# A change to a kernel

A Trainium2 kernel in Tile for eight cores. Each change is traced through the code before it is run; then its result is given, and at the end why.

## The inputs

From the reference program:

~~~python
kernel_name = 'mk_vit_tower_d1_tok_img512_r4_7d5888'
~~~

The reference program's inputs, by name, type and shape, before any split over the cores:

~~~text
x: bfloat16 [64, 3, 64, 64]
L0_tok_W: bfloat16 [128, 768]
L0_tok_b: bfloat16 [128]
L0_attn_Wq: bfloat16 [128, 128]
L0_attn_bq: bfloat16 [128]
L0_attn_Wk: bfloat16 [128, 128]
L0_attn_bk: bfloat16 [128]
L0_attn_Wv: bfloat16 [128, 128]
L0_attn_bv: bfloat16 [128]
L0_attn_Wo: bfloat16 [128, 128]
L0_attn_bo: bfloat16 [128]
L0_ffn_ln_g: bfloat16 [128]
L0_ffn_ln_b: bfloat16 [128]
L0_ffn_w_r: bfloat16 [8, 128]
L0_ffn_b_r: bfloat16 [8]
L0_ffn_W1: bfloat16 [8, 128, 512]
L0_ffn_b1: bfloat16 [8, 512]
L0_ffn_W2: bfloat16 [8, 512, 128]
L0_ffn_b2: bfloat16 [8, 128]
~~~

## The kernel

This version passes the check below.

~~~python
from concourse import mybir
from concourse.libnrt import (
    PhysicalAddress,
    get_dma_mask_from_physical,
    logical_to_physical_core_id,
)
F32 = mybir.dt.float32
BF = mybir.dt.bfloat16
ACT = mybir.ActivationFunctionType
OP = mybir.AluOpType
AX = mybir.AxisListType
SCALE = 1.0 / 128.0**0.5
EPS = 1e-5
def input_shard_spec():
    return {"x": (("core_a", "core_b", "hbm"), None, None, None)}
def kernel(tc, ins, outs):
    nc = tc.nc
    with (
        tc.sbuf_pool(name="sb", bufs=1) as sb,
        tc.psum_pool(name="ps", bufs=1) as ps,
        tc.manual_schedule(),
    ):
        _body(nc, tc, sb, ps, ins, outs[0])
def _body(nc, tc, sb, ps, ins, out):
    def t(shape, name, dt=BF, **kw):
        return sb.tile(shape, dt, name=name, **kw)
    def mm(o, lhsT, rhs, start=False, stop=False):
        nc.tensor.matmul(o, lhsT, rhs, start=start, stop=stop, skip_group_check=True)
    def psum(name, tag, cols=128, dt=F32):
        return ps.tile([128, cols], dt, name=name, tag=f"b{tag}")
    xa = t([96, 2, 512], "xa")
    W = [t([128, 384], f"W{g}") for g in range(2)]
    qkvo = t([128, 4, 128], "qkvo")
    W1 = t([128, 8, 512], "W1")
    W2 = t([128, 8, 4, 128], "W2")
    pad = t([128, 648], "pad")
    pad2 = t([128, 1536], "pad2")
    ident = t([128, 128], "ident")
    cfill = t([128, 128], "cfill")
    cen = t([128, 128], "cen")
    cols = t([128, 2], "cols")
    bk8 = t([128, 128], "bk8")
    nc.gpsimd.dma_start(out=W[1][:], in_=ins["L0_tok_W"][:, 384:768])
    xv = ins["x"][:, :, :, :].flatten().rearrange("(j p f) -> p j f", j=2, p=96)
    for j in range(2):
        nc.sync.dma_start(out=xa[:, j, :], in_=xv[:, j, :])
    nc.sync.dma_start(out=W[0][:], in_=ins["L0_tok_W"][:, 0:384])
    nc.scalar.preload_act_table_set("natural_log_exp_and_others")
    ones = t([128, 128], "ones")
    nc.vector.memset(ones[:], 1.0)
    nc.vector.memset(cfill[:], 1.0 - 1.0 / 128)
    nc.vector.memset(pad[:].bitcast(F32), 0.0)
    navg = t([128, 1], "navg")
    nc.vector.memset(navg[:], -1.0 / 128)
    avg = t([128, 128], "avg")
    nc.vector.memset(avg[:], 1.0 / 128)
    for i, n in ((1, "Wk"), (0, "Wq"), (2, "Wv"), (3, "Wo")):
        nc.sync.dma_start(out=qkvo[:, i, :], in_=ins["L0_attn_" + n][:, :])
    nc.gpsimd.affine_select(
        out=ident[:], in_=ones[:], pattern=[[-1, 128]], base=0, channel_multiplier=1,
        compare_op=OP.is_equal, fill=0.0,
    )
    nc.gpsimd.affine_select(
        out=cen[:], in_=cfill[:], pattern=[[-1, 128]], base=0, channel_multiplier=1,
        compare_op=OP.is_equal, fill=-1.0 / 128,
    )
    nc.gpsimd.dma_start(out=cols[:, 0:1], in_=ins["L0_tok_b"][:, None])
    E1 = t([128, 128], "E1", F32)
    nc.gpsimd.memset(E1[:], EPS / 128)
    Ef = t([128, 2, 128], "Ef", F32)
    nc.gpsimd.memset(Ef[:, 0, :], 1.0)
    nc.gpsimd.memset(Ef[:, 1, :], EPS / (1.0 + EPS))
    mhalf = t([128, 1], "mhalf", F32)
    nc.gpsimd.memset(mhalf[:], -0.5)
    nc.gpsimd.dma_start(out=bk8[:], in_=ins["L0_attn_bk"][None, :].broadcast_to([128, 128]))
    nc.gpsimd.dma_start(out=pad[0:1, 128:256], in_=ins["L0_attn_bq"][None, :])
    nc.gpsimd.dma_start(out=pad[0:1, 256:384], in_=ins["L0_attn_bv"][None, :])
    wkm = t([128, 9, 128], "wkm")
    nc.vector.memset(wkm[:].rearrange("p h d -> p (h d)").bitcast(F32), 0.0)
    perm = t([96, 3, 2, 4, 4], "perm")
    idv = ident[0:96, 0:96].rearrange("p (b c h f) -> p f c b h", b=4, c=3, h=4, f=2)
    for hf in range(2):
        nc.vector.tensor_copy(out=perm[:, :, hf], in_=idv[:, hf])
    permf = perm[:].rearrange("p c f b h -> p (c f b h)")
    Sel = t([128, 8, 8, 16], "Sel")
    nc.vector.tensor_copy(
        out=Sel[:], in_=ident[:].rearrange("p (b j) -> p b j", b=8)[:, :, None, :].broadcast_to([128, 8, 8, 16])
    )
    R = t([128, 8, 128], "R")
    nc.scalar.copy(out=R[:], in_=ident[:, 0:8, None].broadcast_to([128, 8, 128]))
    Lk = t([128, 8, 16], "Lk")
    nc.gpsimd.tensor_tensor(
        out=Lk[:], in0=bk8[:].rearrange("p (h d) -> p h d", h=8),
        in1=ident[:, 0:8, None].broadcast_to([128, 8, 16]), op=OP.mult,
    )
    wkd = wkm[:].rearrange("p h d -> p (h d)").rearrange("p (h d) -> p h d", d=144)[:, :, 0:16]
    nc.gpsimd.tensor_copy(out=wkd, in_=qkvo[:, 1, :].rearrange("p (h d) -> p h d", h=8))
    Zq = t([128, 1152], "Zq")
    nc.gpsimd.memset(Zq[:].bitcast(F32), 0.0)
    nc.gpsimd.memset(pad2[:].bitcast(F32), 0.0)
    def load_W1(k):
        nc.sync.dma_start(
            out=W1[:, 4 * k : 4 * k + 4, :], in_=ins["L0_ffn_W1"][4 * k : 4 * k + 4].rearrange("e d f -> d e f")
        )
    def load_W2(k):
        nc.sync.dma_start(
            out=W2[:, 4 * k : 4 * k + 4, :, :],
            in_=ins["L0_ffn_W2"][4 * k : 4 * k + 4].rearrange("e (p c) d -> p e c d", c=4),
        )
    nc.sync.dma_start(out=pad[0:8, 512:640], in_=ins["L0_ffn_w_r"][:, :])
    nc.sync.dma_start(out=pad[8:9, 512:640], in_=ins["L0_ffn_ln_g"][None, :])
    nc.sync.dma_start(out=pad[9:10, 512:640], in_=ins["L0_ffn_ln_b"][None, :])
    load_W1(0)
    nc.sync.dma_start(out=pad[0:1, 640:648], in_=ins["L0_ffn_b_r"][None, :])
    nc.sync.dma_start(out=cols[:, 1:2], in_=ins["L0_attn_bo"][:, None])
    nc.sync.dma_start(out=pad[0:1, 0:128], in_=ins["L0_tok_b"][None, :])
    nc.sync.dma_start(out=pad[0:1, 384:512], in_=ins["L0_attn_bo"][None, :])
    load_W2(0)
    nc.sync.dma_start(out=pad2[0:8, 0:512], in_=ins["L0_ffn_b1"][:, :])
    nc.sync.dma_start(out=pad2[0:1, 512:1536], in_=ins["L0_ffn_b2"].rearrange("e d -> (e d)")[None, :])
    load_W1(1)
    load_W2(1)
    every = t([128, 4, 256], "every")
    nc.gpsimd.memset(every[:].rearrange("p r d -> p (r d)").bitcast(F32), 0.0)
    xap = t([96, 2, 4, 8, 16], "xap")
    xt = t([128, 6, 2, 2, 16, 2], "xt")
    Wc = t([128, 6, 128], "Wc")
    xTs = [psum("xT0", 1, 512), psum("xT1", 2, 512)]
    Wch = [W[k // 3][:, 128 * (k % 3) : 128 * (k % 3) + 128] for k in range(6)]
    KW = ((0, 3), (3, 4), (4, 6))
    Wcp = [psum(f"Wcp{g}", (3, 5, 4)[g], 128 * (b - a)) for g, (a, b) in enumerate(KW)]
    def centre(g):
        for k in range(*KW[g]):
            o = 128 * (k - KW[g][0])
            mm(Wcp[g][:, o : o + 128], Wch[k], cen[:], start=(o == 0), stop=True)
    def xevac(j, eng):
        for par in range(2):
            eng(
                out=xt[:, :, par, j].rearrange("p k t w -> p w k t"),
                in_=xTs[j][:, 192 * par : 192 * par + 192].rearrange("p (w k t) -> p w k t", w=2, k=6),
            )
    for j in range(2):
        nc.vector.tensor_copy(out=xap[:, j], in_=xa[:, j, :].rearrange("p (r w k) -> p w r k", r=8, w=4))
        for s in range(4):
            wp = 2 * (s % 2) + s // 2
            mm(
                xTs[j][:, 96 * s : 96 * s + 96], xap[:, j, wp].rearrange("p r k -> p (r k)"), permf,
                start=(s == 0), stop=(s == 3),
            )
    centre(0)
    centre(1)
    centre(2)
    xevac(0, nc.scalar.copy)
    xevac(1, nc.vector.tensor_copy)
    for g, eng in enumerate((nc.scalar.copy, nc.scalar.copy, nc.vector.tensor_copy)):
        eng(out=Wc[:, KW[g][0] : KW[g][1], :].rearrange("p k d -> p (k d)"), in_=Wcp[g][:])
    wb = psum("wb", 2, 6)
    for k in range(6):
        mm(wb[:, k : k + 1], Wch[k], navg[:], start=(k == 0), stop=True)
    hcT = psum("hcT", 6)
    mm(hcT[:], cen[:], cols[:, 0:1].broadcast_to([128, 128]), start=True)
    xnat = [xt[:, k].rearrange("p r j t w -> p (j t w) r") for k in range(6)]
    xpos = [xt[:, k].rearrange("p r j t w -> p (r j t w)") for k in range(6)]
    for k in range(6):
        mm(hcT[:], Wc[:, k, :], xnat[k], stop=(k == 5))
    var = psum("var", 7)
    mm(var[:], E1[:], Ef[:, 0, :], start=True)
    WTp = psum("WTp", 5, 768, BF)
    wbs = t([128, 6], "wbs")
    nc.vector.tensor_copy(out=wbs[:], in_=wb[:])
    sq = t([128, 128], "sq")
    nc.scalar.activation(out=sq[:], in_=hcT[:], func=ACT.Square)
    mm(var[:], avg[:], sq[:], stop=True)
    for k in range(6):
        nc.tensor.transpose(WTp[:, 128 * k : 128 * k + 128], Wch[k], ident[:])
    lv = t([128, 128], "lv", F32)
    rb = t([128, 128], "rb", F32)
    nc.scalar.activation(out=lv[:], in_=var[:], func=ACT.Ln)
    nc.scalar.activation(out=rb[:], in_=lv[:], func=ACT.Exp, scale=-0.5)
    Wt = t([128, 6, 128], "Wt")
    nc.vector.tensor_copy(out=Wt[:].rearrange("p k d -> p (k d)"), in_=WTp[:])
    wbB = t([128, 6, 128], "wbB")
    nc.gpsimd.tensor_copy(out=wbB[:], in_=wbs[:, :, None].broadcast_to([128, 6, 128]))
    blocks = t([128, 8, 16], "blocks")
    nc.gpsimd.affine_select(
        out=blocks[:], in_=ones[:].rearrange("p (h j) -> p h j", h=8), pattern=[[-16, 8], [0, 16]],
        base=0, channel_multiplier=1, compare_op=OP.is_ge, fill=0.0,
    )
    nc.gpsimd.affine_select(
        out=blocks[:], in_=blocks[:], pattern=[[16, 8], [0, 16]],
        base=15, channel_multiplier=-1, compare_op=OP.is_ge, fill=0.0,
    )
    blk = blocks[:].rearrange("p h j -> p (h j)")
    hnT = t([128, 128], "hnT")
    nc.vector.tensor_tensor(out=hnT[:], in0=hcT[:], in1=rb[:], op=OP.mult)
    KT = ((0, 64), (64, 96), (96, 128))
    kp = [psum("kp0", 1, 512), psum("kp1", 2, 256), psum("kp2", 0, 256)]
    qp = psum("qp", 5)
    vt = psum("vt", 7)
    for g, (a, b) in enumerate(KT):
        mm(kp[g][:], Lk[:].rearrange("p h d -> p (h d)"), R[:, :, 0 : b - a], start=True)
    mm(qp[:], pad[:, 128:256], ones[:], start=True)
    mm(vt[:], ones[:], pad[:, 256:384], start=True)
    mm(qp[:], qkvo[:, 0, :], hnT[:], stop=True)
    for g, (a, b) in enumerate(KT):
        n = b - a
        for h in range(8):
            mm(kp[g][:, n * h : n * h + n], wkm[:, h, :], hnT[:, a:b], stop=True)
        if g == 1:
            mm(vt[:], hnT[:], qkvo[:, 2, :], stop=True)
    zqv = Zq[:].rearrange("p (b t) -> p b t", t=144)[:, :, 0:16]
    nc.vector.tensor_copy(out=zqv, in_=qp[:].rearrange("p (b t) -> p b t", b=8))
    Kg = [t([128, (b - a) // 16, 8, 16], f"K{g}") for g, (a, b) in enumerate(KT)]
    vs = t([128, 128], "vs")
    def kevac(g, eng):
        eng(
            out=Kg[g][:].rearrange("p b h j -> p h b j"), in_=kp[g][:].rearrange("p (h b j) -> p h b j", h=8, j=16)
        )
    kevac(0, nc.vector.tensor_copy)
    kevac(1, nc.scalar.copy)
    nc.scalar.copy(out=vs[:], in_=vt[:])
    kevac(2, nc.scalar.copy)
    Kb = [(Kg[0][:, b] if b < 4 else Kg[b // 2 - 1][:, b % 2]).rearrange("p h j -> p (h j)") for b in range(8)]
    sC = psum("sC", 6)
    for i, b in enumerate((4, 5, 0, 1, 2, 3, 6, 7)):
        mm(sC[:], Zq[:, 128 * b : 128 * b + 128], Kb[b], start=(i == 0), stop=(i == 7))
    sT = psum("sT", 7)
    for b in range(8):
        mm(sT[:, 16 * b : 16 * b + 16], Kb[b], Zq[:, 144 * b : 144 * b + 16], start=(b == 0))
    vp = [psum("vp0", 3, 512), psum("vp1", 4, 512)]
    for b in range(8):
        mm(
            vp[b // 4][:, (b % 4) * 128 : (b % 4) * 128 + 128], Sel[:, b].rearrange("p h j -> p (h j)"), vs[:],
            start=(b % 4 == 0), stop=True,
        )
    nm = t([128, 8], "nm")
    nc.vector.tensor_reduce(
        out=nm[:], in_=sC[:].rearrange("p (h j) -> p h j", h=8), axis=AX.X, op=OP.max, negate=True
    )
    nmb = t([128, 8, 16], "nmb")
    nc.vector.tensor_copy(out=nmb[:], in_=nm[:, :, None].broadcast_to([128, 8, 16]))
    Vg = [t([128, 4, 128], f"V{g}") for g in range(2)]
    for g in range(2):
        nc.vector.tensor_tensor(
            out=Vg[g][:], in0=vp[g][:].rearrange("p (b d) -> p b d", b=4),
            in1=blk[:, None, :].broadcast_to([128, 4, 128]), op=OP.mult,
        )
    mm(sT[:], nmb[:].rearrange("p h j -> p (h j)"), ident[:], stop=True)
    P = t([128, 128], "P")
    nc.scalar.activation(out=P[:], in_=sT[:], func=ACT.Exp, scale=SCALE)
    x1 = psum("x1", 0)
    mm(x1[:], ones[:], pad[:, 0:128], start=True)
    mm(x1[:], ones[:], pad[:, 384:512])
    for k in range(6):
        mm(x1[:], xpos[k], Wt[:, k, :])
    hT2 = psum("hT2", 2)
    mm(hT2[:], cen[:], cols[:, 0:1].broadcast_to([128, 128]), start=True)
    mm(hT2[:], cen[:], cols[:, 1:2].broadcast_to([128, 128]))
    den = psum("den", 5)
    mm(den[:], blk, P[:], start=True, stop=True)
    for k in range(6):
        mm(hT2[:], Wt[:, k, :], xnat[k])
    at = psum("at", 6)
    for b in range(8):
        mm(at[:, 16 * b : 16 * b + 16], Vg[b // 4][:, b % 4, :], P[:, 16 * b : 16 * b + 16], start=(b == 0), stop=(b == 7))
    gbp = psum("gbp", 7, 128, BF)
    nc.tensor.transpose(gbp[:], pad[:, 512:640], ident[:])
    for k in range(6):
        mm(hT2[:], wbB[:, k, :], xnat[k])
    ld = t([128, 128], "ld", F32)
    rd = t([128, 128], "rd", F32)
    nc.scalar.activation(out=ld[:], in_=den[:], func=ACT.Ln)
    nc.scalar.activation(out=rd[:], in_=ld[:], func=ACT.Exp, scale=-1.0)
    gbt = t([128, 10], "gbt", F32)
    nc.vector.tensor_copy(out=gbt[:], in_=gbp[:, 0:10])
    rs = t([128, 1], "rs", F32)
    nc.vector.tensor_reduce(out=rs[:], in_=qkvo[:, 3, :], axis=AX.X, op=OP.add)
    WoB = t([128, 128], "WoB")
    nc.gpsimd.tensor_scalar(out=WoB[:], in0=ones[:], scalar1=rs[:], scalar2=-1.0 / 128, op0=OP.mult, op1=OP.mult)
    A = t([128, 128], "A")
    nc.vector.tensor_tensor(out=A[:], in0=at[:], in1=rd[:], op=OP.mult)
    mm(hT2[:], qkvo[:, 3, :], A[:])
    mm(hT2[:], WoB[:], A[:], stop=True)
    Ap = t([128, 2, 64], "Ap")
    nc.gpsimd.tensor_copy(out=Ap[:], in_=A[:].rearrange("p (m r) -> p r m", r=2))
    hps = {}
    O = {}
    TAG = (1, 3, 4, 5, 6, 2, 0, 7)
    def bias1(e):
        hps[e] = psum(f"hp{e}", TAG[e], 512)
        for c in range(4):
            mm(hps[e][:, 128 * c : 128 * c + 128], pad2[:, c:512:4], R[:, e, :], start=(c == 0))
    def bias2(e):
        O[e] = psum(f"o{e}", TAG[e])
        mm(O[e][:], ones[:], pad2[:, 512 + 128 * e : 640 + 128 * e], start=True)
    var2 = psum("var2", 7)
    mm(var2[:], E1[:], Ef[:, 1, :], start=True)
    bias1(0)
    sq2 = t([128, 128], "sq2")
    nc.scalar.activation(out=sq2[:], in_=hT2[:], func=ACT.Square)
    mm(var2[:], avg[:], sq2[:], stop=True)
    mm(x1[:], Ap[:].rearrange("p r m -> p (r m)"), qkvo[:, 3, :], stop=True)
    bias1(1)
    bias1(2)
    bias1(3)
    bias1(4)
    lv2 = t([128, 128], "lv2", F32)
    rb2 = t([128, 128], "rb2", F32)
    nc.scalar.activation(out=lv2[:], in_=var2[:], func=ACT.Ln, scale=1.0 + EPS)
    nc.scalar.activation(out=rb2[:], in_=lv2[:], func=ACT.Exp, scale=-0.5)
    nc.scalar.preload_act_table_set("gelu_and_others")
    st = t([128, 6], "st", F32)
    mv = t([128, 2], "mv", F32)
    nc.vector.bn_stats(out=st[:], in_=x1[:])
    nc.vector.bn_aggr(out=mv[:], in_=st[:])
    va = t([128, 1], "va", F32)
    ry = t([128, 1], "ry", F32)
    nc.vector.tensor_scalar(out=va[:], in0=mv[:, 1:2], scalar1=EPS, scalar2=None, op0=OP.add)
    nc.gpsimd.tensor_tensor(out=ry[:], in0=va[:], in1=mhalf[:], op=OP.pow)
    z = t([128, 128], "z", F32)
    nc.vector.tensor_tensor(
        out=z[:].rearrange("p (r m) -> p m r", r=2), in0=hT2[:].rearrange("p (m r) -> p m r", r=2),
        in1=rb2[:].rearrange("p (m r) -> p m r", r=2), op=OP.mult,
    )
    h2 = t([128, 128], "h2")
    nc.vector.tensor_scalar(out=h2[:], in0=z[:], scalar1=gbt[:, 8:9], scalar2=gbt[:, 9:10], op0=OP.mult, op1=OP.add)
    h2f = t([128, 128], "h2f", F32)
    nc.vector.tensor_scalar(out=h2f[:], in0=z[:], scalar1=gbt[:, 8:9], scalar2=gbt[:, 9:10], op0=OP.mult, op1=OP.add)
    ry1 = t([128, 1], "ry1", F32)
    mr = t([128, 1], "mr", F32)
    nc.gpsimd.tensor_scalar(out=ry1[:], in0=ry[:], scalar1=1.0, scalar2=None, op0=OP.add)
    nc.gpsimd.tensor_tensor(out=mr[:], in0=ry[:], in1=mv[:, 0:1], op=OP.mult)
    acc = t([128, 9, 128], "acc", F32)
    nc.vector.tensor_scalar(
        out=acc[:, 0, :], in0=x1[:], scalar1=ry1[:], scalar2=mr[:], op0=OP.mult, op1=OP.subtract
    )
    hids = {}
    def up(e):
        for c in range(4):
            mm(hps[e][:, 128 * c : 128 * c + 128], W1[:, e, c::4], h2[:], stop=True)
    def gelu(e):
        hids[e] = t([128, 4, 128], f"hid{e}")
        nc.scalar.activation(out=hids[e][:].rearrange("p c t -> p (c t)"), in_=hps[e][:], func=ACT.Gelu)
    up(0)
    gelu(0)
    up(1)
    gelu(1)
    lg = psum("lg", 7, 8)
    mm(lg[:], ones[:], pad[:, 640:648], start=True)
    mm(lg[:], h2f[:], gbt[:, 0:8], stop=True)
    up(2)
    lgs = t([128, 8], "lgs", F32)
    nc.vector.tensor_copy(out=lgs[:], in_=lg[:])
    top = t([128, 8], "top", F32)
    nc.vector.max(out=top[:], in_=lgs[:])
    df = t([128, 1], "df", F32)
    nc.vector.tensor_tensor(out=df[:], in0=top[:, 0:1], in1=top[:, 1:2], op=OP.subtract)
    th = t([128, 1], "th", F32)
    nc.scalar.activation(out=th[:], in_=df[:], func=ACT.Tanh, scale=0.5)
    idx = t([128, 8], "idx", mybir.dt.uint32)
    nc.vector.max_index(out=idx[:], in_max=top[:], in_values=lgs[:])
    idxf = t([128, 2], "idxf", F32)
    nc.vector.tensor_copy(out=idxf[:], in_=idx[:, 0:2])
    g2 = t([128, 2], "g2", F32)
    nc.vector.tensor_scalar(out=g2[:, 0:1], in0=th[:], scalar1=0.5, scalar2=0.5, op0=OP.mult, op1=OP.add)
    nc.vector.tensor_scalar(out=g2[:, 1:2], in0=th[:], scalar1=-0.5, scalar2=0.5, op0=OP.mult, op1=OP.add)
    io = t([128, 8], "io", F32)
    nc.gpsimd.iota(io[:], pattern=[[1, 8]], base=0, channel_multiplier=0, allow_small_or_imprecise_dtypes=True)
    gt = t([128, 2, 8], "gt", F32)
    for k in range(2):
        nc.vector.tensor_scalar(
            out=gt[:, k, :], in0=io[:], scalar1=idxf[:, k : k + 1], scalar2=g2[:, k : k + 1],
            op0=OP.is_equal, op1=OP.mult,
        )
    gate = t([128, 8], "gate", F32)
    nc.vector.tensor_tensor(out=gate[:], in0=gt[:, 0, :], in1=gt[:, 1, :], op=OP.add)
    osb = t([128, 128], "osb")
    def down(e):
        bias2(e)
        for c in range(4):
            mm(O[e][:], hids[e][:, c, :], W2[:, e, c, :], stop=True)
        nc.vector.scalar_tensor_tensor(
            out=osb[:] if e == 7 else acc[:, e + 1, :], in0=O[e][:], scalar=gate[:, e : e + 1], in1=acc[:, e, :],
            op0=OP.mult, op1=OP.add,
        )
    gelu(2)
    up(3)
    gelu(3)
    up(4)
    gelu(4)
    bias1(5)
    up(5)
    gelu(5)
    down(0)
    bias1(6)
    up(6)
    gelu(6)
    down(1)
    bias1(7)
    up(7)
    gelu(7)
    for e in range(2, 8):
        down(e)
    with tc.collective(replica_groups=[list(range(8))], shared_outs=[every[:]], sems=1) as cc:
        for arm in tc.SwitchCoreId([mybir.EngineType.Pool], n=128):
            rank = arm.logical % 8
            phys = [
                logical_to_physical_core_id(arm.logical - rank + r, arm.node_id_4, trn_type="TRN2") for r in range(8)
            ]
            assert phys[rank] == arm.pa.phys
            pa = PhysicalAddress.from_phys(phys[0], node_id=arm.node_id_4)
            mask = get_dma_mask_from_physical(phys[rank], phys[0])
            p0 = 64 * (rank % 2)
            for k in range(2):
                cc.remote_dma(
                    every[p0 : p0 + 64, rank // 2, 128 * k : 128 * k + 128], osb[64 * k : 64 * k + 64, :],
                    remote_sem=cc.sems[0], pid=pa.pnc, routing_id=pa.rid, dma_engine_mask=mask,
                )
            if rank == 0:
                total = sum(2 * bin(get_dma_mask_from_physical(p, phys[0])).count("1") for p in phys)
                cc.wait_inc(cc.sems[0], total, acquire=[every[:]])
    ov = out.rearrange("b n d -> (b n d)").rearrange("(r p f) -> p r f", p=128, f=256)
    nc.sync.dma_start(out=ov, in_=every[:])
~~~

## The check

Each version is built for the chip and then run in the instruction-level simulator with its race detector on. The run must end, and the outputs must be finite and agree with the reference within bounds. A version can fail by a data race, a semaphore race, a deadlock, NaN or inf, wrong values, a read of memory that it has not written, or a refusal by the build. The simulator fills memory that was never written with NaN and refuses most reads of bytes that still belong to an earlier tile. Tile gives a tile its slot at its first write; tiles of one tag take their slots in the order in which the code first writes them, while other ready work may be reordered; a deadlock over slots is found when the kernel is built. The race detector takes semaphore waits and drains, with what follows from them, as order. Queue order serves between TensorE's matmuls and transposes, except in the row-tile case below; on another engine it does not order a compute instruction's write after an earlier compute instruction's read, whatever the distance. It also counts as data races, when nothing orders them, two engines on one PSUM bank and 32-partition quadrant, reads included; two matmuls from different row tiles of one tiling mode into one bank and quadrant; and two Pool instructions in which different Q7 cores both read or both write the same 16 partitions, the cores being counted from each operand's start partition. A wait on an engine's compute instruction covers its earlier compute instructions. Most reads of SBUF or PSUM bytes last written under another tensor's name are refused, padding included.

## Change 1, to the kernel above

~~~diff
--- before.py
+++ after.py
@@ -29,12 +29,12 @@
     def psum(name, tag, cols=128, dt=F32):
         return ps.tile([128, cols], dt, name=name, tag=f"b{tag}")
     xa = t([96, 2, 512], "xa")
-    W = [t([128, 384], f"W{g}") for g in range(2)]
+    W = [t([128, 384], f"tokW{g}") for g in range(2)]
     qkvo = t([128, 4, 128], "qkvo")
     W1 = t([128, 8, 512], "W1")
     W2 = t([128, 8, 4, 128], "W2")
     pad = t([128, 648], "pad")
-    pad2 = t([128, 1536], "pad2")
+    pad2 = t([128, 640], "pad2")
     ident = t([128, 128], "ident")
     cfill = t([128, 128], "cfill")
     cen = t([128, 128], "cen")
@@ -117,7 +117,7 @@
     nc.sync.dma_start(out=pad[0:1, 384:512], in_=ins["L0_attn_bo"][None, :])
     load_W2(0)
     nc.sync.dma_start(out=pad2[0:8, 0:512], in_=ins["L0_ffn_b1"][:, :])
-    nc.sync.dma_start(out=pad2[0:1, 512:1536], in_=ins["L0_ffn_b2"].rearrange("e d -> (e d)")[None, :])
+    nc.sync.dma_start(out=pad2[0:8, 512:640], in_=ins["L0_ffn_b2"][:, :])
     load_W1(1)
     load_W2(1)
     every = t([128, 4, 256], "every")
@@ -154,6 +154,8 @@
     xevac(1, nc.vector.tensor_copy)
     for g, eng in enumerate((nc.scalar.copy, nc.scalar.copy, nc.vector.tensor_copy)):
         eng(out=Wc[:, KW[g][0] : KW[g][1], :].rearrange("p k d -> p (k d)"), in_=Wcp[g][:])
+    var = psum("var", 7)
+    mm(var[:], E1[:], Ef[:, 0, :], start=True)
     wb = psum("wb", 2, 6)
     for k in range(6):
         mm(wb[:, k : k + 1], Wch[k], navg[:], start=(k == 0), stop=True)
@@ -163,22 +165,26 @@
     xpos = [xt[:, k].rearrange("p r j t w -> p (r j t w)") for k in range(6)]
     for k in range(6):
         mm(hcT[:], Wc[:, k, :], xnat[k], stop=(k == 5))
-    var = psum("var", 7)
-    mm(var[:], E1[:], Ef[:, 0, :], start=True)
-    WTp = psum("WTp", 5, 768, BF)
+    WTp = psum("WTp", 3, 768, BF)
     wbs = t([128, 6], "wbs")
     nc.vector.tensor_copy(out=wbs[:], in_=wb[:])
+    rs = t([128, 1], "rs", F32)
+    nc.vector.tensor_reduce(out=rs[:], in_=qkvo[:, 3, :], axis=AX.X, op=OP.add)
     sq = t([128, 128], "sq")
     nc.scalar.activation(out=sq[:], in_=hcT[:], func=ACT.Square)
     mm(var[:], avg[:], sq[:], stop=True)
     for k in range(6):
         nc.tensor.transpose(WTp[:, 128 * k : 128 * k + 128], Wch[k], ident[:])
+    gbp = psum("gbp", 4, 128, BF)
+    nc.tensor.transpose(gbp[:], pad[:, 512:640], ident[:])
     lv = t([128, 128], "lv", F32)
     rb = t([128, 128], "rb", F32)
     nc.scalar.activation(out=lv[:], in_=var[:], func=ACT.Ln)
     nc.scalar.activation(out=rb[:], in_=lv[:], func=ACT.Exp, scale=-0.5)
     Wt = t([128, 6, 128], "Wt")
-    nc.vector.tensor_copy(out=Wt[:].rearrange("p k d -> p (k d)"), in_=WTp[:])
+    nc.scalar.copy(out=Wt[:].rearrange("p k d -> p (k d)"), in_=WTp[:])
+    gbt = t([128, 10], "gbt", F32)
+    nc.scalar.copy(out=gbt[:], in_=gbp[:, 0:10])
     wbB = t([128, 6, 128], "wbB")
     nc.gpsimd.tensor_copy(out=wbB[:], in_=wbs[:, :, None].broadcast_to([128, 6, 128]))
     blocks = t([128, 8, 16], "blocks")
@@ -191,10 +197,12 @@
         base=15, channel_multiplier=-1, compare_op=OP.is_ge, fill=0.0,
     )
     blk = blocks[:].rearrange("p h j -> p (h j)")
+    WoB = t([128, 128], "WoB")
+    nc.gpsimd.tensor_scalar(out=WoB[:], in0=ones[:], scalar1=rs[:], scalar2=-1.0 / 128, op0=OP.mult, op1=OP.mult)
     hnT = t([128, 128], "hnT")
     nc.vector.tensor_tensor(out=hnT[:], in0=hcT[:], in1=rb[:], op=OP.mult)
-    KT = ((0, 64), (64, 96), (96, 128))
-    kp = [psum("kp0", 1, 512), psum("kp1", 2, 256), psum("kp2", 0, 256)]
+    KT = ((0, 48), (48, 96), (96, 128))
+    kp = [psum("kp0", 1, 384), psum("kp1", 2, 384), psum("kp2", 0, 256)]
     qp = psum("qp", 5)
     vt = psum("vt", 7)
     for g, (a, b) in enumerate(KT):
@@ -202,11 +210,12 @@
     mm(qp[:], pad[:, 128:256], ones[:], start=True)
     mm(vt[:], ones[:], pad[:, 256:384], start=True)
     mm(qp[:], qkvo[:, 0, :], hnT[:], stop=True)
-    for g, (a, b) in enumerate(KT):
+    for g in (1, 0, 2):
+        a, b = KT[g]
         n = b - a
         for h in range(8):
             mm(kp[g][:, n * h : n * h + n], wkm[:, h, :], hnT[:, a:b], stop=True)
-        if g == 1:
+        if g == 2:
             mm(vt[:], hnT[:], qkvo[:, 2, :], stop=True)
     zqv = Zq[:].rearrange("p (b t) -> p b t", t=144)[:, :, 0:16]
     nc.vector.tensor_copy(out=zqv, in_=qp[:].rearrange("p (b t) -> p b t", b=8))
@@ -218,11 +227,11 @@
         )
     kevac(0, nc.vector.tensor_copy)
     kevac(1, nc.scalar.copy)
+    kevac(2, nc.scalar.copy)
     nc.scalar.copy(out=vs[:], in_=vt[:])
-    kevac(2, nc.scalar.copy)
-    Kb = [(Kg[0][:, b] if b < 4 else Kg[b // 2 - 1][:, b % 2]).rearrange("p h j -> p (h j)") for b in range(8)]
+    Kb = [Kg[b // 3][:, b % 3].rearrange("p h j -> p (h j)") for b in range(8)]
     sC = psum("sC", 6)
-    for i, b in enumerate((4, 5, 0, 1, 2, 3, 6, 7)):
+    for i, b in enumerate((3, 4, 5, 0, 1, 2, 6, 7)):
         mm(sC[:], Zq[:, 128 * b : 128 * b + 128], Kb[b], start=(i == 0), stop=(i == 7))
     sT = psum("sT", 7)
     for b in range(8):
@@ -258,25 +267,19 @@
     mm(hT2[:], cen[:], cols[:, 1:2].broadcast_to([128, 128]))
     den = psum("den", 5)
     mm(den[:], blk, P[:], start=True, stop=True)
+    var2 = psum("var2", 7)
+    mm(var2[:], E1[:], Ef[:, 1, :], start=True)
     for k in range(6):
         mm(hT2[:], Wt[:, k, :], xnat[k])
     at = psum("at", 6)
     for b in range(8):
         mm(at[:, 16 * b : 16 * b + 16], Vg[b // 4][:, b % 4, :], P[:, 16 * b : 16 * b + 16], start=(b == 0), stop=(b == 7))
-    gbp = psum("gbp", 7, 128, BF)
-    nc.tensor.transpose(gbp[:], pad[:, 512:640], ident[:])
     for k in range(6):
         mm(hT2[:], wbB[:, k, :], xnat[k])
     ld = t([128, 128], "ld", F32)
     rd = t([128, 128], "rd", F32)
     nc.scalar.activation(out=ld[:], in_=den[:], func=ACT.Ln)
     nc.scalar.activation(out=rd[:], in_=ld[:], func=ACT.Exp, scale=-1.0)
-    gbt = t([128, 10], "gbt", F32)
-    nc.vector.tensor_copy(out=gbt[:], in_=gbp[:, 0:10])
-    rs = t([128, 1], "rs", F32)
-    nc.vector.tensor_reduce(out=rs[:], in_=qkvo[:, 3, :], axis=AX.X, op=OP.add)
-    WoB = t([128, 128], "WoB")
-    nc.gpsimd.tensor_scalar(out=WoB[:], in0=ones[:], scalar1=rs[:], scalar2=-1.0 / 128, op0=OP.mult, op1=OP.mult)
     A = t([128, 128], "A")
     nc.vector.tensor_tensor(out=A[:], in0=at[:], in1=rd[:], op=OP.mult)
     mm(hT2[:], qkvo[:, 3, :], A[:])
@@ -290,18 +293,12 @@
         hps[e] = psum(f"hp{e}", TAG[e], 512)
         for c in range(4):
             mm(hps[e][:, 128 * c : 128 * c + 128], pad2[:, c:512:4], R[:, e, :], start=(c == 0))
-    def bias2(e):
-        O[e] = psum(f"o{e}", TAG[e])
-        mm(O[e][:], ones[:], pad2[:, 512 + 128 * e : 640 + 128 * e], start=True)
-    var2 = psum("var2", 7)
-    mm(var2[:], E1[:], Ef[:, 1, :], start=True)
-    bias1(0)
     sq2 = t([128, 128], "sq2")
     nc.scalar.activation(out=sq2[:], in_=hT2[:], func=ACT.Square)
+    for e in range(3):
+        bias1(e)
     mm(var2[:], avg[:], sq2[:], stop=True)
     mm(x1[:], Ap[:].rearrange("p r m -> p (r m)"), qkvo[:, 3, :], stop=True)
-    bias1(1)
-    bias1(2)
     bias1(3)
     bias1(4)
     lv2 = t([128, 128], "lv2", F32)
@@ -309,14 +306,12 @@
     nc.scalar.activation(out=lv2[:], in_=var2[:], func=ACT.Ln, scale=1.0 + EPS)
     nc.scalar.activation(out=rb2[:], in_=lv2[:], func=ACT.Exp, scale=-0.5)
     nc.scalar.preload_act_table_set("gelu_and_others")
+    bias1(7)
     st = t([128, 6], "st", F32)
     mv = t([128, 2], "mv", F32)
     nc.vector.bn_stats(out=st[:], in_=x1[:])
-    nc.vector.bn_aggr(out=mv[:], in_=st[:])
-    va = t([128, 1], "va", F32)
-    ry = t([128, 1], "ry", F32)
-    nc.vector.tensor_scalar(out=va[:], in0=mv[:, 1:2], scalar1=EPS, scalar2=None, op0=OP.add)
-    nc.gpsimd.tensor_tensor(out=ry[:], in0=va[:], in1=mhalf[:], op=OP.pow)
+    x1s = t([128, 128], "x1s", F32)
+    nc.vector.tensor_copy(out=x1s[:], in_=x1[:])
     z = t([128, 128], "z", F32)
     nc.vector.tensor_tensor(
         out=z[:].rearrange("p (r m) -> p m r", r=2), in0=hT2[:].rearrange("p (m r) -> p m r", r=2),
@@ -326,14 +321,9 @@
     nc.vector.tensor_scalar(out=h2[:], in0=z[:], scalar1=gbt[:, 8:9], scalar2=gbt[:, 9:10], op0=OP.mult, op1=OP.add)
     h2f = t([128, 128], "h2f", F32)
     nc.vector.tensor_scalar(out=h2f[:], in0=z[:], scalar1=gbt[:, 8:9], scalar2=gbt[:, 9:10], op0=OP.mult, op1=OP.add)
-    ry1 = t([128, 1], "ry1", F32)
-    mr = t([128, 1], "mr", F32)
-    nc.gpsimd.tensor_scalar(out=ry1[:], in0=ry[:], scalar1=1.0, scalar2=None, op0=OP.add)
-    nc.gpsimd.tensor_tensor(out=mr[:], in0=ry[:], in1=mv[:, 0:1], op=OP.mult)
-    acc = t([128, 9, 128], "acc", F32)
-    nc.vector.tensor_scalar(
-        out=acc[:, 0, :], in0=x1[:], scalar1=ry1[:], scalar2=mr[:], op0=OP.mult, op1=OP.subtract
-    )
+    lg = psum("lg", 0, 8)
+    mm(lg[:], ones[:], pad[:, 640:648], start=True)
+    bias1(5)
     hids = {}
     def up(e):
         for c in range(4):
@@ -343,64 +333,99 @@
         nc.scalar.activation(out=hids[e][:].rearrange("p c t -> p (c t)"), in_=hps[e][:], func=ACT.Gelu)
     up(0)
     gelu(0)
+    mm(lg[:], h2f[:], gbt[:, 0:8], stop=True)
     up(1)
-    gelu(1)
-    lg = psum("lg", 7, 8)
-    mm(lg[:], ones[:], pad[:, 640:648], start=True)
-    mm(lg[:], h2f[:], gbt[:, 0:8], stop=True)
-    up(2)
     lgs = t([128, 8], "lgs", F32)
     nc.vector.tensor_copy(out=lgs[:], in_=lg[:])
     top = t([128, 8], "top", F32)
     nc.vector.max(out=top[:], in_=lgs[:])
-    df = t([128, 1], "df", F32)
-    nc.vector.tensor_tensor(out=df[:], in0=top[:, 0:1], in1=top[:, 1:2], op=OP.subtract)
-    th = t([128, 1], "th", F32)
-    nc.scalar.activation(out=th[:], in_=df[:], func=ACT.Tanh, scale=0.5)
+    hs = t([128, 1], "hs", F32)
+    nc.vector.tensor_tensor(out=hs[:], in0=top[:, 0:1], in1=top[:, 1:2], op=OP.add)
     idx = t([128, 8], "idx", mybir.dt.uint32)
     nc.vector.max_index(out=idx[:], in_max=top[:], in_values=lgs[:])
+    hs2 = t([128, 1], "hs2", F32)
+    nc.vector.tensor_scalar(out=hs2[:], in0=hs[:], scalar1=-0.5, scalar2=None, op0=OP.mult)
+    th = t([128, 8], "th", F32)
+    nc.scalar.activation(out=th[:], in_=lgs[:], func=ACT.Tanh, bias=hs2[:])
     idxf = t([128, 2], "idxf", F32)
     nc.vector.tensor_copy(out=idxf[:], in_=idx[:, 0:2])
-    g2 = t([128, 2], "g2", F32)
-    nc.vector.tensor_scalar(out=g2[:, 0:1], in0=th[:], scalar1=0.5, scalar2=0.5, op0=OP.mult, op1=OP.add)
-    nc.vector.tensor_scalar(out=g2[:, 1:2], in0=th[:], scalar1=-0.5, scalar2=0.5, op0=OP.mult, op1=OP.add)
+    mv_ = nc.vector.bn_aggr(out=mv[:], in_=st[:])
     io = t([128, 8], "io", F32)
     nc.gpsimd.iota(io[:], pattern=[[1, 8]], base=0, channel_multiplier=0, allow_small_or_imprecise_dtypes=True)
+    gbf = t([128, 128], "gbf")
+    nc.gpsimd.memset(gbf[:], 0.0)
     gt = t([128, 2, 8], "gt", F32)
     for k in range(2):
         nc.vector.tensor_scalar(
-            out=gt[:, k, :], in0=io[:], scalar1=idxf[:, k : k + 1], scalar2=g2[:, k : k + 1],
-            op0=OP.is_equal, op1=OP.mult,
-        )
+            out=gt[:, k, :], in0=io[:], scalar1=idxf[:, k : k + 1], scalar2=0.5, op0=OP.is_equal, op1=OP.mult
+        )
+    va = t([128, 1], "va", F32)
+    ry = t([128, 1], "ry", F32)
+    nc.vector.tensor_scalar(out=va[:], in0=mv[:, 1:2], scalar1=EPS, scalar2=None, op0=OP.add)
+    nc.gpsimd.tensor_tensor(out=ry[:], in0=va[:], in1=mhalf[:], op=OP.pow)
+    sel = t([128, 8], "sel", F32)
+    nc.vector.tensor_tensor(out=sel[:], in0=gt[:, 0, :], in1=gt[:, 1, :], op=OP.add)
     gate = t([128, 8], "gate", F32)
-    nc.vector.tensor_tensor(out=gate[:], in0=gt[:, 0, :], in1=gt[:, 1, :], op=OP.add)
+    nc.vector.scalar_tensor_tensor(out=gate[:], in0=th[:], scalar=1.0, in1=sel[:], op0=OP.add, op1=OP.mult)
+    nc.gpsimd.tensor_copy(out=gbf[:, 0:8], in_=gate[:])
+    ry1 = t([128, 1], "ry1", F32)
+    mr = t([128, 1], "mr", F32)
+    nc.gpsimd.tensor_scalar(out=ry1[:], in0=ry[:], scalar1=1.0, scalar2=None, op0=OP.add)
+    nc.gpsimd.tensor_tensor(out=mr[:], in0=ry[:], in1=mv[:, 0:1], op=OP.mult)
+    acc = t([128, 9, 128], "acc", F32)
+    res = t([128, 128], "res", F32)
+    nc.gpsimd.tensor_scalar(
+        out=res[:], in0=x1s[:], scalar1=ry1[:], scalar2=mr[:], op0=OP.mult, op1=OP.subtract
+    )
     osb = t([128, 128], "osb")
     def down(e):
-        bias2(e)
+        O[e] = psum(f"o{e}", TAG[e])
         for c in range(4):
-            mm(O[e][:], hids[e][:, c, :], W2[:, e, c, :], stop=True)
+            mm(O[e][:], hids[e][:, c, :], W2[:, e, c, :], start=(c == 0), stop=(c == 3))
+    def gated(e, out, in1):
         nc.vector.scalar_tensor_tensor(
-            out=osb[:] if e == 7 else acc[:, e + 1, :], in0=O[e][:], scalar=gate[:, e : e + 1], in1=acc[:, e, :],
-            op0=OP.mult, op1=OP.add,
-        )
+            out=out, in0=O[e][:], scalar=gate[:, e : e + 1], in1=in1, op0=OP.mult, op1=OP.add
+        )
+    gelu(1)
+    up(2)
     gelu(2)
     up(3)
     gelu(3)
     up(4)
     gelu(4)
-    bias1(5)
+    down(0)
     up(5)
     gelu(5)
-    down(0)
+    down(1)
     bias1(6)
+    up(7)
+    gelu(7)
+    down(2)
     up(6)
     gelu(6)
-    down(1)
-    bias1(7)
-    up(7)
-    gelu(7)
-    for e in range(2, 8):
-        down(e)
+    gTp = psum("gTp", 3, 128, BF)
+    nc.tensor.transpose(gTp[:], gbf[:], ident[:])
+    gT = t([128, 128], "gT")
+    down(3)
+    nc.vector.scalar_tensor_tensor(
+        out=acc[:, 0, :], in0=O[0][:], scalar=gate[:, 0:1], in1=res[:], op0=OP.mult, op1=OP.add
+    )
+    nc.vector.tensor_copy(out=gT[:], in_=gTp[:])
+    b2p = psum("b2p", 3)
+    down(4)
+    mm(b2p[:], gT[:], pad2[:, 512:640], start=True, stop=True)
+    nc.vector.tensor_scalar(out=acc[:, 1, :], in0=O[1][:], scalar1=gate[:, 1:2], scalar2=None, op0=OP.mult)
+    gated(2, acc[:, 2, :], acc[:, 0, :])
+    gated(3, acc[:, 3, :], acc[:, 1, :])
+    down(5)
+    nc.vector.tensor_tensor(out=acc[:, 4, :], in0=b2p[:], in1=acc[:, 2, :], op=OP.add)
+    gated(4, acc[:, 5, :], acc[:, 3, :])
+    down(7)
+    gated(5, acc[:, 6, :], acc[:, 4, :])
+    nc.gpsimd.tensor_tensor(out=acc[:, 7, :], in0=acc[:, 5, :], in1=acc[:, 6, :], op=OP.add)
+    gated(7, acc[:, 8, :], acc[:, 7, :])
+    down(6)
+    gated(6, osb[:], acc[:, 8, :])
     with tc.collective(replica_groups=[list(range(8))], shared_outs=[every[:]], sems=1) as cc:
         for arm in tc.SwitchCoreId([mybir.EngineType.Pool], n=128):
             rank = arm.logical % 8
~~~

### Trace

1. Hunks in order:
- `W` tiles renamed `tokW0/1`; `pad2` shrinks from 1536 to 640 columns; `b2` now lands in `pad2[0:8, 512:640]`.
- `var` (b7) opens earlier. `WTp` moves b5 to b3. `gbp` moves b7 to b4. `rs`, `gbt` and `WoB` move up; ScalarE now evacuates `Wt` and `gbt`.
- `KT` becomes 48/48/32, with new `Kb` and `sC` orders; `kevac(2)` and `vs` swap.
- `var2` (b7) moves up; `bias2` is removed; `bias1` calls are reordered; `x1s` is added; `lg` moves to b0.
- The gate is rebuilt from `hs`, `hs2`, `th`, `sel` and copied to `gbf`; `res` is computed on Pool.
- `down` splits from `gated`; `gTp` and `b2p` are added on b3; the `acc` chain is regrouped.

2. Names. Does the rename leave a reader on an old name? `W` is a Python list, and the DMAs and `Wch` all index it, so every reader follows. The old `W1` name coincided with the FFN weight tile, and the new name separates them. Growth is about 0.75 KiB per partition. No fault.

3. `pad2`. The Pool memset through `bitcast(F32)` covers 320 words, which is 640 bf16, the whole tile. DMAs then fill rows 0..7. `bias1` reads `pad2[:, c:512:4]`, 128 columns, and the late matmul reads 512:640. Rows 8..127 are zero there. All bytes are written.

4. Early banks.
- b7 runs var, vt, sT, var2, hp7, o7. `var` is read by the Ln to `lv`, `vt` by the `vs` copy, `sT` by the Exp to `P`, `var2` by the Ln to `lv2`. Each reader stands before the next first write.
- b3 begins Wcp0, WTp, vp0, hp1. Wcp0 is read by a ScalarE copy, WTp by the `Wt` copy, vp0 by the `Vg` multiply.
- b4 begins Wcp2, gbp, vp1, hp2, with readers the VectorE copy to `Wc`, the `gbt` copy and the `Vg` multiply.
- Is a bf16 PSUM read legal on ScalarE? The Trainium skill's PSUM page allows reads of any dtype there, and the output is fp32 SBUF. It closes.

5. Shapes of the K split. For g=0, n=48, so `kp0` holds 8·48=384 columns and the bias rhs `R[:, :, 0:48]` also gives 384. For g=1 it is the same, tokens 48..95. For g=2, n=32 gives 256. `Kg` has 3, 3 and 2 blocks. `Kb` at b=0 is Kg[0] block 0, at b=5 Kg[1] block 2, at b=7 Kg[2] block 1. `vt` closes after g=2, before `vs`. Correct.

6. Does `lg` on b0 wait for something behind itself? `x1` is read by `bn_stats` and the `x1s` copy, both on VectorE ahead of `z`. For its slot the first `lg` matmul waits only for those, and `x1` closed earlier on TensorE. `bias1(5)` on b2 waits for `sq2` and `z`; `z` needs `rb2`, which needs `var2`, closed earlier. `bias1(6)` on b0 waits for the `lgs` copy. No cycle here.

7. Gate arithmetic. `hs2` is -(t0+t1)/2, so `th` at the best expert is tanh((t0-t1)/2). `gate = (th+1)*sel` with `sel` 0.5 gives sigmoid(t0-t1), and for the second expert the complement; others get 0. The old `g2` gave the same values. `hs2` is written before the Tanh reads it.

8. Pool additions. `iota`, `memset`, `tensor_copy`, `pow` and `res` touch SBUF only and start at partition 0, so the Q7 core shares coincide. `x1s` replaces the PSUM operand for `res`. Legal memory throughout.

9. Sum chain. acc0 = res+o0, acc1 = o1, acc2 = o2+acc0, acc3 = o3+acc1, acc4 = b2p+acc2, acc5 = o4+acc3, acc6 = o5+acc4, acc7 = acc5+acc6, acc8 = o7+acc7, osb = o6+acc8. Each expert enters once, and `gT` times the `b2` rows gives the gated biases. Values would agree.

10. Late b3. `TAG` is (1, 3, 4, 5, 6, 2, 0, 7), so `O[1]` sits on b3. First writes on b3 run hp1, o1 in `down(1)`, `gTp = psum("gTp", 3, 128, BF)`, then `b2p = psum("b2p", 3)`. With `bufs=1` the transpose into `gTp` cannot take the slot until o1's last reader finishes. Which line reads o1? Only `nc.vector.tensor_scalar(out=acc[:, 1, :], in0=O[1][:], ...)`.

11. Where does that reader stand on VectorE? The written order is acc0 from `O[0]`, then `nc.vector.tensor_copy(out=gT[:], in_=gTp[:])`, then the `acc[:, 1, :]` line. VectorE's queue is strict FIFO per the Trainium skill's TensorE page. Hence the gT copy waits for the transpose, the transpose waits for the slot of o1, and o1 is released by an instruction behind the gT copy. The cycle is gTp write, o1 release, acc1, gT copy, gTp write.

12. Could a reordering break it? The acc1 line needs only `O[1]` and `gate`, both available, so a scheduler free to pull it ahead of the gT copy would escape. The body runs under `tc.manual_schedule()`, and the hand-laid interleaving suggests that each engine keeps the written order. The name is the only printed evidence, so some doubt remains.

13. Other late banks.
- `down(0)` on b1 waits for gelu(0), `down(2)` on b4 for gelu(2), `down(3)` on b5 for gelu(3), all issued before.
- `down(7)` on b7 waits for gelu(7), and `down(6)` on b0 for gelu(6).
- `b2p` waits for the gT copy, which its operand needs anyway.
- Only the step from o1 to gTp points backwards.

14. Weighing. Values, shapes, operand memories and the remaining banks close. The b3 handover from o1 to gTp closes a cycle on every schedule that keeps the written VectorE order, and it would be met while building, before any data matters. The forecast is a deadlock over the slot of tag b3, with a pass possible only if the acc1 read is moved ahead.

Verdict before the run: it deadlocks (chance of passing: 24 in 100).

### Result

The version deadlocked.

~~~text
concourse.bass_interp.DeadlockException: Deadlock detected!
Tile gTp_554 (needed by I-555, InstMatmult from kernel.py::407) is waiting for a slot of tag 'b3' of pool 'ps' (bufs=1); all of that tag's slots are held by o1_527.
If the tiles on a line above must be live at the same time, raise bufs= for their tag or give some of them another tag.
Core 0, ins I-558, InstMatmult from kernel.py::28 deadlocked waiting for instruction I-555, InstMatmult from kernel.py::407 to start in instruction I-558
Core 0, ins I-559, InstMatmult from kernel.py::28 deadlocked waiting for instruction I-558, InstMatmult from kernel.py::28 to start in instruction I-559
Core 0, ins I-560, InstMatmult from kernel.py::28 deadlocked waiting for instruction I-559, InstMatmult from kernel.py::28 to start in instruction I-560
Core 0, ins I-563, InstTensorCopy from kernel.py::413 deadlocked waiting for instruction I-555, InstMatmult from kernel.py::407 to complete in instruction I-563
Core 0, ins I-570, InstMatmult from kernel.py::28 deadlocked waiting for instruction I-563, InstTensorCopy from kernels/tile_own_a56f78fe
~~~

## Trying a fix

Step 11 found this fault: `gTp_554` (I-555, line 407) needs the b3 slot held by `o1_527`, while I-563, the `gT` copy at line 413, waits for I-555 ahead of `acc[:, 1, :]`, o1's sole reader. A repair must put that read before the `gT` copy.

~~~diff
--- before.py
+++ after.py
@@ -404,4 +404,5 @@
     up(6)
     gelu(6)
+    nc.vector.tensor_scalar(out=acc[:, 1, :], in0=O[1][:], scalar1=gate[:, 1:2], scalar2=None, op0=OP.mult)
     gTp = psum("gTp", 3, 128, BF)
     nc.tensor.transpose(gTp[:], gbf[:], ident[:])
@@ -415,5 +416,4 @@
     down(4)
     mm(b2p[:], gT[:], pad2[:, 512:640], start=True, stop=True)
-    nc.vector.tensor_scalar(out=acc[:, 1, :], in0=O[1][:], scalar1=gate[:, 1:2], scalar2=None, op0=OP.mult)
     gated(2, acc[:, 2, :], acc[:, 0, :])
     gated(3, acc[:, 3, :], acc[:, 1, :])
~~~

The moved read needs only `gate` and `O[1]`, both produced by earlier work, so o1 can leave b3 before the transpose, and `b2p` then waits only for the `gT` copy. No tile, byte or value changes. The other late banks have their readers ahead of the next first write. What remains is a second fault that the build deadlock hid, such as a race or a tolerance on the bf16 gates; that risk is modest. Chance of passing: 87 in 100.

The patched version passed the check.

The pass confirms that the read of `O[1]` queued behind the `gT` copy was the only fault the check met; the patched version was not run on a chip. The patch cures the fault for the check and keeps the change. It gives up the written order of the first two writes into `acc`: the one of `acc[:, 0, :]` now stands behind the one of `acc[:, 1, :]` on VectorE. Moving the `gT` copy and what needs it below that read would also mend it (not run). The try's "must" is too strong: with `gTp` on b1 the read could stay behind the `gT` copy, because the reader of `O[0]`, the tile before it there, stands ahead of that copy.

## Why change 1 failed

With `bufs=1`, a tile's first write waits for the last reader of the tag's previous tile, so that reader must not be queued behind anything that needs the new tile. Within an engine the order rests here on `tc.manual_schedule()`, under which each engine keeps the written order. Before the change no tile followed `O[1]` on b3, so no first write waited for its reader.

On a chip. The build stops while the instructions are being ordered, so no program exists and nothing reaches a chip.

The trace in hindsight. The forecast was right, and by the true cause: steps 10 and 11 hold and decide the case. Step 4's "the output is fp32 SBUF" holds for `gbt` only: `Wt`, the other ScalarE copy of a bf16 PSUM tile, is bf16 in SBUF, and the read is legal all the same. Step 8 lists `iota` and `pow` as additions although both were on Pool before, and it leaves out the new Pool add into `acc[:, 7, :]`, which also touches SBUF only. Step 12 was the open doubt, whether the `acc[:, 1, :]` multiply could be pulled ahead; the deadlock shows that it was not, and the pass of the patched version, which writes it ahead, agrees. Step 2's growth of 0.75 KiB assumes that tile names act as tags, which no printed line of `t` shows.

To carry over. When a change gives a tile a tag with `bufs=1`, find the last reader of the tag's previous tile and check that it is not queued, on its engine, behind an instruction that needs the new tile.
